# A change to a kernel

A Trainium2 kernel in Tile for eight cores. Each change is traced through the code before it is run; then its result is given, and at the end why.

## The inputs

From the reference program:

~~~python
kernel_name = 'mk_cond_seq_d1_seqx_r2_fb68ff'
~~~

The reference program's inputs, by name, type and shape, before any split over the cores:

~~~text
x: bfloat16 [64, 128, 512]
cond_2048: bfloat16 [64, 1024]
L0_cond_ln_g: bfloat16 [512]
L0_cond_ln_b: bfloat16 [512]
L0_cond_ada_w: bfloat16 [1536, 1024]
L0_cond_ada_b: bfloat16 [1536]
L0_cond_in_proj_w: bfloat16 [2048, 512]
L0_cond_conv_w: bfloat16 [1024, 4]
L0_cond_conv_b: bfloat16 [1024]
L0_cond_x_proj_w: bfloat16 [96, 1024]
L0_cond_dt_proj_w: bfloat16 [1024, 64]
L0_cond_dt_proj_b: bfloat16 [1024]
L0_cond_A_log: bfloat16 [1024, 16]
L0_cond_D_param: bfloat16 [1024]
L0_cond_out_proj_w: bfloat16 [512, 1024]
~~~

## The kernel

This version passes the check below. Lines that stand in the diff are not repeated here, as marked.

~~~python
# ... lines 1 to 3 stand in the diff
BF = mybir.dt.bfloat16
F32 = mybir.dt.float32
AF = mybir.ActivationFunctionType
# ... lines 7 to 17 stand in the diff
    nc = tc.nc
# ... lines 19 to 32 stand in the diff
        ones1 = big("ones1", [1, 256])
        inT = big("inT", [128, 4, 2048])
        outT = big("outT", [128, 8, 512])
        xpT = big("xpT", [128, 8, 96])
        dtT = big("dtT", [65, 1024])
        convd = big("convd", [128, 8, 5, 128])
        convb = big("convb", [1, 1024])
        Arep = big("Arep", [128, 1024])
        Srep = big("Srep", [128, 512])
        Trep = big("Trep", [128, 512])
        Grep = big("Grep", [128, 512])
# ... lines 44 to 145 stand in the diff
            nc.vector.tensor_tensor(Srep[:], sc1[:], lgr[:], ALU.mult)
# ... lines 147 to 334 stand in the diff
~~~

## The check

Each version is built for the chip and then run in the instruction-level simulator with its race detector on. The run must end, and the outputs must be finite and agree with the reference within bounds. A version can fail by a data race, a semaphore race, a deadlock, NaN or inf, wrong values, a read of memory that it has not written, or a refusal by the build. The simulator fills memory that was never written with NaN and refuses most reads of bytes that still belong to an earlier tile. Tile gives a tile its slot at its first write; tiles of one tag take their slots in the order in which the code first writes them, while other ready work may be reordered; a deadlock over slots is found when the kernel is built.

## Change 1, to the kernel above

~~~diff
--- before.py
+++ after.py
@@ -1,3 +1,4 @@
+from contextlib import ExitStack
 from concourse import mybir, bass
 from concourse.libnrt import PhysicalAddress, logical_to_physical_core_id, get_dma_mask_from_physical
 import concourse.tile as tile
@@ -7,11 +8,12 @@
 ALU = mybir.AluOpType
 ET = mybir.EngineType
 PSUM = bass.MemoryType.PSUM
+AX = mybir.AxisListType
+TS = 16
 TD = 32
 NCH = 128 // TD
-TS = 16
-SUBS = TD // TS
 TA = 4
+ND = 320
 def input_shard_spec():
     return {"x": (("core_a", "core_b", "hbm"), None, None), "cond_2048": (("core_a", "core_b", "hbm"), None)}
 def kernel(tc, ins, outs):
@@ -19,14 +21,16 @@
     out = outs[0]
     P = {k[len("L0_cond_"):]: v for k, v in ins.items() if k.startswith("L0_cond_")}
     x, cond = ins["x"], ins["cond_2048"]
-    pid = nc.partition_id()
-    recv = nc.dram_tensor("recv", [8, 128, 8 * 512], BF)
+    pid = nc.sync.partition_id()
+    recv = nc.dram_tensor("recv", [8, 8, 128, 512], BF)
     def dap(t, off, ap):
         return bass.AP(tensor=t, offset=off, ap=ap)
-    from contextlib import ExitStack
-    with ExitStack() as es:
+    es = ExitStack()
+    with es:
         cst = es.enter_context(tc.sbuf_pool(name="cst", bufs=1))
-        drp = es.enter_context(tc.tile_pool(name="drp", bufs=2, space=bass.MemoryType.DRAM))
+        wk = es.enter_context(tc.sbuf_pool(name="wk", bufs=2))
+        drp = es.enter_context(tc.tile_pool(name="drp", bufs=3, space=bass.MemoryType.DRAM))
+        pd = es.enter_context(tc.tile_pool(name="pd", bufs=2, space=PSUM))
         def big(name, shape, dt=BF):
             return cst.tile(shape, dt, name=name)
         ident = big("ident", [128, 128])
@@ -44,102 +48,91 @@
         msk = big("msk", [128, TS, 8, 16])
         sel = big("sel", [128, TS])
         bm = big("bm", [128, TS, 8])
-        obuf = big("obuf", [128, 8, 512])
+        bmt = big("bmt", [128, 8, 16])
         xall = big("xall", [128, 8, 512])
         mv = big("mv", [128, 8, 2], F32)
         rstd = big("rstd", [128, 8], F32)
-        for i in range(8):
-            nc.gpsimd.dma_start(out=xall[:, i], in_=x[:, i * TS:i * TS + TS, :])
-        for i in range(8):
-            st = cst.tile([128, 6], F32, name="st", bufs=2)
-            nc.vector.bn_stats(st[:], xall[:, i])
-            nc.vector.bn_aggr(mv[:, i], st[:])
-        nc.vector.tensor_scalar(rstd[:], mv[:, :, 1], 1e-5, None, ALU.add)
-        nc.scalar.activation(rstd[:], rstd[:], AF.Sqrt)
-        nc.vector.reciprocal(rstd[:], rstd[:])
-        with tc.sbuf_pool(name="ld", bufs=1) as ld, tc.tile_pool(name="pw", bufs=4, space=PSUM) as pw:
+        def pdt():
+            return pd.tile([128, 512], F32, name="pdt")
+        def pdb():
+            return pd.tile([128, 1024], BF, name="pdb", tag="pdt")
+        with tc.sbuf_pool(name="ld", bufs=1) as ld, tc.tile_pool(name="pw", bufs=2, space=PSUM) as pw:
             crep = ld.tile([128, 1024], BF, name="crep")
-            nc.sync.dma_start(out=crep[:], in_=dap(cond, 0, [[1024, 8], [0, 16], [1, 1024]]))
-            adan = ld.tile([128, 12, 1024], BF, name="adan")
-            nc.sync.dma_start(out=adan[:], in_=P["ada_w"][:, :].rearrange("(o p) d -> p o d", p=128))
-            inn = ld.tile([128, 16, 512], BF, name="inn")
-            nc.scalar.dma_start(out=inn[:], in_=P["in_proj_w"][:, :].rearrange("(o p) d -> p o d", p=128))
-            outn = ld.tile([128, 4, 1024], BF, name="outn")
-            nc.scalar.dma_start(out=outn[:], in_=P["out_proj_w"][:, :].rearrange("(o p) d -> p o d", p=128))
-            xpn = ld.tile([96, 1024], BF, name="xpn")
-            nc.sync.dma_start(out=xpn[:], in_=P["x_proj_w"][:, :])
-            dtn = ld.tile([128, 8, 64], BF, name="dtn")
-            nc.sync.dma_start(out=dtn[:], in_=P["dt_proj_w"][:, :].rearrange("(o p) d -> p o d", p=128))
-            nc.sync.dma_start(out=dtT[64:65, :], in_=P["dt_proj_b"][:].unsqueeze(0))
-            nc.sync.dma_start(out=convb[:], in_=P["conv_b"][:].unsqueeze(0))
-            coef = ld.tile([128, 8, 5], BF, name="coef")
-            nc.sync.dma_start(out=coef[:, :, 0:4], in_=P["conv_w"][:, :].rearrange("(o p) k -> p o k", p=128))
-            nc.sync.dma_start(out=coef[:, :, 4:5], in_=P["D_param"][:].rearrange("(o p) -> p o", p=128).unsqueeze(2))
-            alog = ld.tile([128, 8, 16], BF, name="alog")
-            nc.sync.dma_start(out=alog[:], in_=P["A_log"][:, :].rearrange("(o p) k -> p o k", p=128))
+            nc.scalar.dma_start(out=crep[:], in_=dap(cond, 0, [[1024, 8], [0, 16], [1, 1024]]))
+            adaT = ld.tile([128, 8, 1536], BF, name="adaT")
+            for k in range(8):
+                nc.sync.dma_start_transpose(out=adaT[:, k], in_=P["ada_w"][:, 128 * k:128 * k + 128])
+            for i in range(8):
+                nc.gpsimd.dma_start(out=xall[:, i], in_=x[:, i * TS:i * TS + TS, :])
+            for k in range(4):
+                nc.sync.dma_start_transpose(out=inT[:, k], in_=P["in_proj_w"][:, 128 * k:128 * k + 128])
             adab = ld.tile([1, 1536], BF, name="adab")
-            nc.sync.dma_start(out=adab[:], in_=P["ada_b"][:].unsqueeze(0))
+            nc.scalar.dma_start(out=adab[:], in_=P["ada_b"][:].unsqueeze(0))
             lgr = ld.tile([128, 512], BF, name="lgr")
             lbr = ld.tile([128, 512], BF, name="lbr")
-            nc.sync.dma_start(out=lgr[:], in_=dap(P["ln_g"], 0, [[0, 128], [1, 512]]))
-            nc.sync.dma_start(out=lbr[:], in_=dap(P["ln_b"], 0, [[0, 128], [1, 512]]))
+            nc.scalar.dma_start(out=lgr[:], in_=dap(P["ln_g"], 0, [[0, 128], [1, 512]]))
+            nc.scalar.dma_start(out=lbr[:], in_=dap(P["ln_b"], 0, [[0, 128], [1, 512]]))
+            coef = ld.tile([128, 8, 5], BF, name="coef")
+            nc.scalar.dma_start(out=coef[:, :, 0:4], in_=P["conv_w"][:, :].rearrange("(o p) k -> p o k", p=128))
+            nc.scalar.dma_start(out=coef[:, :, 4:5], in_=P["D_param"][:].rearrange("(o p) -> p o", p=128).unsqueeze(2))
+            nc.scalar.dma_start(out=convb[:], in_=P["conv_b"][:].unsqueeze(0))
+            dtn = ld.tile([128, 8, 64], BF, name="dtn")
+            nc.scalar.dma_start(out=dtn[:], in_=P["dt_proj_w"][:, :].rearrange("(o p) d -> p o d", p=128))
+            nc.scalar.dma_start(out=dtT[64:65, :], in_=P["dt_proj_b"][:].unsqueeze(0))
+            alog = ld.tile([128, 8, 16], BF, name="alog")
+            nc.scalar.dma_start(out=alog[:], in_=P["A_log"][:, :].rearrange("(o p) k -> p o k", p=128))
+            xpn = ld.tile([96, 1024], BF, name="xpn")
+            nc.scalar.dma_start(out=xpn[:], in_=P["x_proj_w"][:, :])
+            for k in range(8):
+                nc.sync.dma_start_transpose(out=outT[:, k], in_=P["out_proj_w"][:, 128 * k:128 * k + 128])
             nc.gpsimd.memset(ident[:], 1.0)
             nc.gpsimd.affine_select(out=ident[:], in_=ident[:], compare_op=ALU.is_equal, fill=0.0, base=0,
                                     pattern=[[-1, 128]], channel_multiplier=1)
             nc.gpsimd.memset(ones1[:], 1.0)
+            for m in range(8):
+                for k in range(5):
+                    eng = nc.vector if (m * 5 + k) % 3 else nc.gpsimd
+                    eng.tensor_tensor(convd[:, m, k], ident[:], coef[:, m, k:k + 1].broadcast_to([128, 128]), ALU.mult)
             nc.gpsimd.memset(msk[:], 1.0)
             nc.gpsimd.affine_select(out=msk[:], in_=msk[:], compare_op=ALU.is_equal, fill=0.0, base=0,
                                     pattern=[[-1, TS], [-16, 8], [0, 16]], channel_multiplier=1)
             self_ = ld.tile([128, TS], F32, name="self_")
-            nc.vector.tensor_reduce(self_[:], msk[:, :, :, 0], mybir.AxisListType.X, ALU.add)
+            nc.vector.tensor_reduce(self_[:], msk[:, :, :, 0], AX.X, ALU.add)
             nc.vector.tensor_copy(sel[:], self_[:])
-            nc.gpsimd.memset(bm[:], 1.0)
-            nc.gpsimd.affine_select(out=bm[:], in_=bm[:], compare_op=ALU.is_ge, fill=0.0, base=0,
-                                    pattern=[[0, TS], [-16, 8]], channel_multiplier=1)
-            nc.gpsimd.affine_select(out=bm[:], in_=bm[:], compare_op=ALU.is_ge, fill=0.0, base=15,
-                                    pattern=[[0, TS], [16, 8]], channel_multiplier=-1)
-            nc.gpsimd.tensor_tensor(convd[:].rearrange("p m k j -> p (m k) j"),
-                                    ident[:].unsqueeze(1).broadcast_to([128, 40, 128]),
-                                    coef[:].rearrange("p m k -> p (m k)").unsqueeze(2).broadcast_to([128, 40, 128]),
-                                    ALU.mult)
-            ev = [0]
-            def evac(o, i):
-                ev[0] += 1
-                if ev[0] % 2:
-                    nc.vector.tensor_copy(o, i)
-                else:
-                    nc.scalar.copy(o, i)
-            def transposes(dst, blocks, rows=128):
+            for m_, pat in ((bm, [0, TS, 8]), (bmt, [8, 0, 16])):
+                p1 = [[0, TS], [-16, 8]] if m_ is bm else [[-16, 8], [0, 16]]
+                p2 = [[0, TS], [16, 8]] if m_ is bm else [[16, 8], [0, 16]]
+                nc.gpsimd.memset(m_[:], 1.0)
+                nc.gpsimd.affine_select(out=m_[:], in_=m_[:], compare_op=ALU.is_ge, fill=0.0, base=0,
+                                        pattern=p1, channel_multiplier=1)
+                nc.gpsimd.affine_select(out=m_[:], in_=m_[:], compare_op=ALU.is_ge, fill=0.0, base=15,
+                                        pattern=p2, channel_multiplier=-1)
+            def transposes(eng, dst, blocks, rows=128):
                 pt = pw.tile([128, 8, 128], BF, name="pt")
                 w = blocks[0].shape[0]
                 for i, b in enumerate(blocks):
                     nc.tensor.transpose(pt[0:rows, i, 0:w], b, ident[0:w, 0:w])
-                evac(dst, pt[0:rows, 0:len(blocks), 0:w])
-            aexp = ld.tile([128, 8, 16], BF, name="aexp")
-            aexf = ld.tile([128, 8, 16], F32, name="aexf")
-            nc.scalar.activation(aexf[:], alog[:], AF.Exp)
-            nc.vector.tensor_scalar(aexp[:], aexf[:], -1.0, None, ALU.mult)
-            ar = ld.tile([128, 8, 8, 16], BF, name="ar")
-            nc.vector.tensor_copy(ar[:], aexp[:].unsqueeze(2).broadcast_to([128, 8, 8, 16]))
-            transposes(Arep[:].rearrange("p (m d) -> p m d", m=8), [ar[:, m].rearrange("p b n -> p (b n)") for m in range(8)])
-            for k in range(4):
-                for h in range(2):
-                    transposes(inT[:, k, 1024 * h:1024 * h + 1024].rearrange("p (m d) -> p m d", m=8),
-                               [inn[:, 8 * h + m, 128 * k:128 * k + 128] for m in range(8)])
+                if eng is nc.vector:
+                    eng.tensor_copy(dst, pt[0:rows, 0:len(blocks), 0:w])
+                else:
+                    eng.copy(dst, pt[0:rows, 0:len(blocks), 0:w])
             csil = ld.tile([128, 1024], BF, name="csil")
             nc.scalar.activation(csil[:], crep[:], AF.Silu)
             cT = ld.tile([128, 8, 128], BF, name="cT")
-            transposes(cT[:], [csil[:, 128 * k:128 * k + 128] for k in range(8)])
-            adaT = ld.tile([128, 8, 12, 128], BF, name="adaT")
+            transposes(nc.vector, cT[:], [csil[:, 128 * k:128 * k + 128] for k in range(8)])
+            pa = pw.tile([128, 3, 512], F32, name="pa", bufs=1)
             for k in range(8):
-                transposes(adaT[:, k, 0:8], [adan[:, o, 128 * k:128 * k + 128] for o in range(8)])
-                transposes(adaT[:, k, 8:12], [adan[:, o, 128 * k:128 * k + 128] for o in range(8, 12)])
-            pa = pw.tile([128, 3, 512], F32, name="pa", bufs=1)
-            for j in range(3):
-                for k in range(8):
-                    nc.tensor.matmul(pa[:, j], cT[:, k], adaT[:, k, 4 * j:4 * j + 4].rearrange("p a b -> p (a b)"),
-                                     start=k == 0, stop=False)
+                for j in (1, 0, 2):
+                    nc.tensor.matmul(pa[:, j], cT[:, k], adaT[:, k, 512 * j:512 * j + 512], start=k == 0, stop=False)
+            for j in (1, 0, 2):
                 nc.tensor.matmul(pa[:, j], ones1[:, 0:128], adab[:, 512 * j:512 * j + 512], start=False, stop=True)
+            for i in range(8):
+                st = cst.tile([128, 6], F32, name="st", bufs=2)
+                nc.vector.bn_stats(st[:], xall[:, i])
+                nc.vector.bn_aggr(mv[:, i], st[:])
+            nc.vector.tensor_scalar(rstd[:], mv[:, :, 1], 1e-5, None, ALU.add)
+            nc.scalar.activation(rstd[:], rstd[:], AF.Sqrt)
+            nc.vector.reciprocal(rstd[:], rstd[:])
             sc1 = ld.tile([128, 512], F32, name="sc1")
             tmp = ld.tile([128, 512], F32, name="tmp")
             nc.vector.tensor_scalar(sc1[:], pa[:, 1], 1.0, None, ALU.add)
@@ -147,188 +140,288 @@
             nc.vector.tensor_tensor(tmp[:], sc1[:], lbr[:], ALU.mult)
             nc.vector.tensor_tensor(Trep[:], tmp[:], pa[:, 0], ALU.add)
             nc.scalar.copy(Grep[:], pa[:, 2])
-            transposes(xpT[:], [xpn[:, 128 * k:128 * k + 128] for k in range(8)])
-            transposes(dtT[0:64, :].rearrange("p (m d) -> p m d", m=8), [dtn[:, m] for m in range(8)], rows=64)
-            for k in range(8):
-                transposes(outT[:, k].rearrange("p (m d) -> p m d", m=4),
-                           [outn[:, m, 128 * k:128 * k + 128] for m in range(4)])
-        wk = es.enter_context(tc.sbuf_pool(name="wk", bufs=2))
-        ap_ = es.enter_context(tc.sbuf_pool(name="ap", bufs=5))
-        gp = es.enter_context(tc.sbuf_pool(name="gp", bufs=6))
-        pd = es.enter_context(tc.tile_pool(name="pd", bufs=2, space=PSUM))
-        ph = es.enter_context(tc.tile_pool(name="ph", bufs=2, space=PSUM))
-        py = es.enter_context(tc.tile_pool(name="py", bufs=1, space=PSUM))
-        def pdt():
-            return pd.tile([128, 512], F32, name="pdt")
-        def pdb():
-            return pd.tile([128, 1024], BF, name="pdb", tag="pdt")
+            transposes(nc.scalar, xpT[:], [xpn[:, 128 * k:128 * k + 128] for k in range(8)])
+            transposes(nc.scalar, dtT[0:64, :].rearrange("p (m d) -> p m d", m=8), [dtn[:, m] for m in range(8)], rows=64)
+            aexp = ld.tile([128, 8, 16], BF, name="aexp")
+            aexf = ld.tile([128, 8, 16], F32, name="aexf")
+            nc.scalar.activation(aexf[:], alog[:], AF.Exp)
+            nc.vector.tensor_scalar(aexp[:], aexf[:], -1.0, None, ALU.mult)
+            ar = ld.tile([128, 8, 8, 16], BF, name="ar")
+            nc.vector.tensor_copy(ar[:], aexp[:].unsqueeze(2).broadcast_to([128, 8, 8, 16]))
+            transposes(nc.vector, Arep[:].rearrange("p (m d) -> p m d", m=8),
+                       [ar[:, m].rearrange("p b n -> p (b n)") for m in range(8)])
         xin_prev = [None]
+        blocks = {}
         def dense(c):
-            xnT = wk.tile([128, 4, 8, TD], BF, name="xnT")
-            xts = []
-            for s in range(SUBS):
-                t0 = c * TD + s * TS
-                i = c * SUBS + s
-                xt = xall[:, i]
-                xts.append(xt)
+            xhs = []
+            for s in range(2):
+                i = 2 * c + s
                 xh = wk.tile([128, 512], BF, name="xh")
-                nc.vector.tensor_scalar(xh[:], xt, mv[:, i, 0:1], rstd[:, i:i + 1], ALU.subtract, ALU.mult)
-                nc.gpsimd.tensor_tensor(xh[:], xh[:], Srep[:], ALU.mult)
-                nc.gpsimd.tensor_tensor(xh[:], xh[:], Trep[:], ALU.add)
-                pt = pdb()
+                nc.vector.tensor_scalar(xh[:], xall[:, i], mv[:, i, 0:1], rstd[:, i:i + 1], ALU.subtract, ALU.mult)
+                nc.vector.tensor_tensor(xh[:], xh[:], Srep[:], ALU.mult)
+                xhs.append(xh)
+                yield
+            xnT = wk.tile([128, 4, 2, 128], BF, name="xnT")
+            for s in range(2):
+                pt = pdt()
                 for k in range(4):
-                    nc.tensor.transpose(pt[:, 128 * k:128 * k + 128], xh[:, 128 * k:128 * k + 128], ident[:])
-                nc.scalar.copy(xnT[:, :, :, s * TS:s * TS + TS],
-                               pt[:, 0:512].rearrange("p (k b t) -> p k b t", k=4, b=8))
-            xin = wk.tile([128, 8, 8, TD + 3], BF, name="xin")
-            sz = wk.tile([128, 8, 8, TD], BF, name="sz")
-            u = wk.tile([128, 8, 8, TD], BF, name="u")
+                    ks = slice(128 * k, 128 * k + 128)
+                    nc.tensor.matmul(pt[:, ks], xhs[s][:, ks], ident[:], start=k == 0, stop=False, skip_group_check=True)
+                    nc.tensor.matmul(pt[:, ks], Trep[:, ks], ident[:], start=False, stop=k == 3, skip_group_check=True)
+                nc.scalar.copy(xnT[:, :, s], pt[:].rearrange("p (k t) -> p k t", k=4))
+                yield
+            xin = wk.tile([128, 8, 2, 8, TS + 3], BF, name="xin")
+            sz = wk.tile([128, 8, 2, 128], BF, name="sz", bufs=3)
+            u = wk.tile([128, 8, 2, 128], BF, name="u")
             if c == 0:
-                nc.gpsimd.memset(xin[:, :, :, 0:3], 0.0)
+                nc.gpsimd.memset(xin[:, :, 0, :, 0:3], 0.0)
             else:
-                nc.gpsimd.tensor_copy(xin[:, :, :, 0:3], xin_prev[0][:, :, :, TD:TD + 3])
+                nc.gpsimd.tensor_copy(xin[:, :, 0, :, 0:3], xin_prev[0][:, :, 1, :, TS:TS + 3])
             xin_prev[0] = xin
-            NT = 8 * TD
-            G = 512 // NT
-            for m in range(0, 16, G):
+            for m in range(0, 16, 2):
                 pp = pdt()
-                for g in range(G):
+                for g in range(2):
                     for k in range(4):
-                        nc.tensor.matmul(pp[:, g * NT:g * NT + NT], inT[:, k, 128 * (m + g):128 * (m + g) + 128],
-                                         xnT[:, k].rearrange("p b t -> p (b t)"), start=k == 0, stop=k == 3)
-                pv = pp[:].rearrange("p (g b t) -> p g b t", g=G, b=8)
+                        nc.tensor.matmul(pp[:, g * 256:g * 256 + 256], inT[:, k, 128 * (m + g):128 * (m + g) + 128],
+                                         xnT[:, k].rearrange("p s t -> p (s t)"), start=k == 0, stop=k == 3)
+                    if g == 0:
+                        yield
                 if m < 8:
-                    nc.vector.tensor_copy(xin[:, m:m + G, :, 3:3 + TD], pv)
+                    nc.scalar.copy(xin[:, m:m + 2, :, :, 3:3 + TS].rearrange("p g s b t -> p g (s b) t"),
+                                   pp[:].rearrange("p (g q t) -> p g q t", g=2, t=TS))
                 else:
-                    nc.scalar.activation(sz[:, m - 8:m - 8 + G], pv, AF.Silu)
-            for m in range(0, 8, G):
+                    nc.scalar.activation(sz[:, m - 8:m - 6], pp[:].rearrange("p (g s t) -> p g s t", g=2, s=2), AF.Silu)
+                if m == 6:
+                    nc.gpsimd.tensor_copy(xin[:, :, 1, :, 0:3], xin[:, :, 0, :, TS:TS + 3])
+                yield
+            for m in range(0, 8, 2):
                 pp = pdt()
-                for g in range(G):
-                    o = pp[:, g * NT:g * NT + NT]
+                for g in range(2):
+                    o = pp[:, g * 256:g * 256 + 256]
                     for k in range(4):
-                        nc.tensor.matmul(o, convd[:, m + g, k], xin[:, m + g, :, k:k + TD], start=k == 0, stop=False)
-                    nc.tensor.matmul(o, convb[:, 128 * (m + g):128 * (m + g) + 128], ones1[:, 0:NT], start=False, stop=True)
-                nc.scalar.activation(u[:, m:m + G], pp[:].rearrange("p (g b t) -> p g b t", g=G, b=8), AF.Silu)
+                        nc.tensor.matmul(o, convd[:, m + g, k],
+                                         xin[:, m + g, :, :, k:k + TS].rearrange("p s b t -> p (s b) t"),
+                                         start=k == 0, stop=False)
+                    nc.tensor.matmul(o, convb[:, 128 * (m + g):128 * (m + g) + 128], ones1[:], start=False, stop=True)
+                    if g == 0:
+                        yield
+                nc.scalar.activation(u[:, m:m + 2], pp[:].rearrange("p (g s t) -> p g s t", g=2, s=2), AF.Silu)
+                yield
             pr = pdt()
             for k in range(8):
-                nc.tensor.matmul(pr[0:64, 0:NT], xpT[:, k, 0:64], u[:, k].rearrange("p b t -> p (b t)"),
+                nc.tensor.matmul(pr[0:64, 0:256], xpT[:, k, 0:64], u[:, k].rearrange("p s t -> p (s t)"),
                                  start=k == 0, stop=k == 7)
-            dr = wk.tile([65, 8, TD], BF, name="dr")
+            dr = wk.tile([65, 2, 128], BF, name="dr")
             nc.gpsimd.memset(dr[64:65], 1.0)
-            nc.scalar.copy(dr[0:64], pr[0:64, 0:NT].rearrange("p (b t) -> p b t", b=8))
-            res = []
-            for s in range(SUBS):
-                ts = slice(s * TS, s * TS + TS)
-                us = wk.tile([128, 8, 8, TS], BF, name="us")
-                nc.gpsimd.tensor_copy(us[:], u[:, :, :, ts])
-                drs = wk.tile([65, 8, TS], BF, name="drs")
-                nc.gpsimd.tensor_copy(drs[:], dr[:, :, ts])
+            nc.scalar.copy(dr[0:64], pr[0:64, 0:256].rearrange("p (s t) -> p s t", s=2))
+            yield
+            dts, dus = [], []
+            for s in range(2):
                 dt = wk.tile([128, 1024], BF, name="dt")
                 for j in range(2):
                     pp = pdt()
-                    nc.tensor.matmul(pp[:], drs[:].rearrange("p b t -> p (b t)"), dtT[:, 512 * j:512 * j + 512],
-                                     start=True, stop=True)
+                    nc.tensor.matmul(pp[:], dr[:, s], dtT[:, 512 * j:512 * j + 512], start=True, stop=True)
                     nc.scalar.activation(dt[:, 512 * j:512 * j + 512], pp[:], AF.Softplus)
                 scr = drp.tile([8, TS, 1024], BF, name="scr")
                 nc.sync.dma_start(out=scr[:, :, :].rearrange("b t d -> (b t) d"), in_=dt[:])
+                blocks[2 * c + s] = dict(scr=scr, sz=sz, u=u, s=s)
+                dts.append(dt)
+                yield
+            for s in range(2):
+                R = blocks[2 * c + s]
                 ut = pdb()
                 for m in range(8):
-                    nc.tensor.transpose(ut[:, 128 * m:128 * m + 128], us[:, m].rearrange("p b t -> p (b t)"), ident[:])
-                du = wk.tile([128, 1024], BF, name="du", bufs=2 * SUBS)
-                nc.vector.tensor_tensor(du[:], ut[:], dt[:], ALU.mult)
+                    nc.tensor.transpose(ut[:, 128 * m:128 * m + 128], u[:, m, s], ident[:])
+                du = wk.tile([128, 1024], BF, name="du", bufs=4)
+                nc.vector.tensor_tensor(du[:], ut[:], dts[s][:], ALU.mult)
+                R["du"] = du
+                yield
                 pb = pdt()
                 for k in range(8):
-                    nc.tensor.matmul(pb[:, 0:32], us[:, k].rearrange("p b t -> p (b t)"), xpT[:, k, 64:96],
-                                     start=k == 0, stop=k == 7)
+                    nc.tensor.matmul(pb[:, 0:32], u[:, k, s], xpT[:, k, 64:96], start=k == 0, stop=k == 7)
                 bc = wk.tile([128, 32], BF, name="bc")
-                nc.vector.tensor_copy(bc[:], pb[:, 0:32])
-                Bs = wk.tile([128, TS, 8, 16], BF, name="Bs")
-                nc.vector.tensor_tensor(Bs[:].rearrange("p t b n -> p (t b) n"), msk[:].rearrange("p t b n -> p (t b) n"),
-                                        bc[:, 0:16].unsqueeze(1).broadcast_to([128, 8 * TS, 16]), ALU.mult)
+                nc.scalar.copy(bc[:], pb[:, 0:32])
+                yield
+                Bs = wk.tile([128, TS, 8, 16], BF, name="Bs", bufs=3)
+                for h in range(2):
+                    hs = slice(8 * h, 8 * h + 8)
+                    nc.vector.tensor_tensor(Bs[:, hs].rearrange("p t b n -> p (t b) n"),
+                                            msk[:, hs].rearrange("p t b n -> p (t b) n"),
+                                            bc[:, 0:16].unsqueeze(1).broadcast_to([128, 64, 16]), ALU.mult)
+                    if h == 0:
+                        yield
+                R["Bs"] = Bs
                 Cm = wk.tile([128, 8, 16], BF, name="Cm")
-                nc.vector.tensor_tensor(Cm[:], bmt[:], bc[:, 16:32].unsqueeze(1).broadcast_to([128, 8, 16]), ALU.mult)
+                nc.gpsimd.tensor_tensor(Cm[:], bmt[:], bc[:, 16:32].unsqueeze(1).broadcast_to([128, 8, 16]), ALU.mult)
+                cb = wk.tile([128, 16], F32, name="cb")
+                cb1 = wk.tile([128, 1], F32, name="cb1")
+                nc.vector.tensor_tensor(cb[:], bc[:, 0:16], bc[:, 16:32], ALU.mult)
+                nc.vector.tensor_reduce(cb1[:], cb[:], AX.X, ALU.add)
+                dcb = wk.tile([128, 128], BF, name="dcb", bufs=3)
+                nc.gpsimd.tensor_scalar(dcb[:], ident[:], cb1[:], None, ALU.mult)
+                R["dcb"] = dcb
+                yield
                 pc = pdt()
                 nc.tensor.matmul(pc[:, 0:TS], Cm[:].rearrange("p b n -> p (b n)"), sel[:], start=True, stop=True)
                 cc_ = wk.tile([128, TS], BF, name="cc_")
-                nc.vector.tensor_copy(cc_[:], pc[:, 0:TS])
-                Cb = wk.tile([128, TS, 8], BF, name="Cb")
-                nc.vector.tensor_tensor(Cb[:], bm[:], cc_[:].unsqueeze(2).broadcast_to([128, TS, 8]), ALU.mult)
-                cb = wk.tile([128, 16], F32, name="cb")
-                cb1 = wk.tile([128, 1], F32, name="cb1")
-                nc.vector.tensor_tensor(cb[:], bc[:, 0:16], bc[:, 16:32], ALU.mult)
-                nc.vector.tensor_reduce(cb1[:], cb[:], mybir.AxisListType.X, ALU.add)
-                dcb = wk.tile([128, 128], BF, name="dcb")
-                nc.vector.tensor_scalar(dcb[:], ident[:], cb1[:], None, ALU.mult)
-                res.append(dict(scr=scr, us=us, du=du, Bs=Bs, Cb=Cb, dcb=dcb, xt=xts[s], sz=sz, ts=ts))
-            return res
-        bmt = big("bmt", [128, 8, 16])
-        nc.gpsimd.memset(bmt[:], 1.0)
-        nc.gpsimd.affine_select(out=bmt[:], in_=bmt[:], compare_op=ALU.is_ge, fill=0.0, base=0,
-                                pattern=[[-16, 8], [0, 16]], channel_multiplier=1)
-        nc.gpsimd.affine_select(out=bmt[:], in_=bmt[:], compare_op=ALU.is_ge, fill=0.0, base=15,
-                                pattern=[[16, 8], [0, 16]], channel_multiplier=-1)
-        Hprev = [None, None]
-        def block(i, R):
-            Y = py.tile([128, 8, 8, TS], F32, name="Y")
-            for m in range(8):
-                ym = Y[:, m].rearrange("p b t -> p (b t)")
-                nc.tensor.matmul(ym, convd[:, m, 4], R["us"][:, m].rearrange("p b t -> p (b t)"),
-                                 start=m % 4 == 0, stop=False, skip_group_check=True)
+                nc.scalar.copy(cc_[:], pc[:, 0:TS])
+                Cb = wk.tile([128, TS, 8], BF, name="Cb", bufs=3)
+                nc.gpsimd.tensor_tensor(Cb[:], bm[:], cc_[:].unsqueeze(2).broadcast_to([128, TS, 8]), ALU.mult)
+                R["Cb"] = Cb
+                yield
+        ap_ = es.enter_context(tc.sbuf_pool(name="ap", bufs=4))
+        gp = es.enter_context(tc.sbuf_pool(name="gp", bufs=6))
+        ph = es.enter_context(tc.tile_pool(name="ph", bufs=2, space=PSUM))
+        py = es.enter_context(tc.tile_pool(name="py", bufs=1, space=PSUM))
+        ats = {}
+        def decay_load(q):
+            i, r = divmod(q * TA, TS)
+            at = ap_.tile([128, TA, 1024], BF, name="at")
+            nc.sync.dma_start(out=at[:], in_=blocks[i]["scr"][:, r:r + TA, :].rearrange("b t d -> b (t d)")
+                              .unsqueeze(1).broadcast_to([8, 16, TA * 1024]))
+            ats[q] = at
+        def decay_mul(q, h):
+            at = ats[q]
+            r = slice(2 * h, 2 * h + 2)
+            nc.vector.tensor_tensor(at[:, r, 0:ND], at[:, r, 0:ND], Arep[:, 0:ND].unsqueeze(1).broadcast_to([128, 2, ND]), ALU.mult)
+            nc.gpsimd.tensor_tensor(at[:, r, ND:1024], at[:, r, ND:1024],
+                                    Arep[:, ND:1024].unsqueeze(1).broadcast_to([128, 2, 1024 - ND]), ALU.mult)
+        def decay_exp(q, r):
+            nc.scalar.activation(ats[q][:, r], ats[q][:, r], AF.Exp)
+        H = [None, None]
+        g = {}
+        Y = {}
+        ypend = []
+        def inject(t, j):
+            i, tl = divmod(t, TS)
+            R = blocks[i]
+            h = ph.tile([128, 512], F32, name="H%d" % j)
+            nc.tensor.matmul(h[:], R["Bs"][:, tl].rearrange("p b n -> p (b n)"), R["du"][:, 512 * j:512 * j + 512],
+                             start=True, stop=t == 0)
+            return h
+        def carry(t, j, h):
+            nc.tensor.matmul(h[:], ident[:], g[t][:, 512 * j:512 * j + 512], start=False, stop=True)
+        def ydiag(i, half):
+            R = blocks[i]
+            if half == 0:
+                Y[i] = py.tile([128, 8, 8, TS], F32, name="Y")
+            for m in range(4 * half, 4 * half + 4):
+                ym = Y[i][:, m].rearrange("p b t -> p (b t)")
+                nc.tensor.matmul(ym, convd[:, m, 4], R["u"][:, m, R["s"]], start=m % 4 == 0, stop=False, skip_group_check=True)
                 nc.tensor.matmul(ym, R["du"][:, 128 * m:128 * m + 128], R["dcb"][:], start=False, stop=False,
                                  skip_group_check=True)
-            at = None
-            for tl in range(TS):
-                t = i * TS + tl
-                if tl % TA == 0:
-                    at = ap_.tile([128, TA, 1024], BF, name="at")
-                    nc.sync.dma_start(out=at[:], in_=R["scr"][:, tl:tl + TA, :].rearrange("b t d -> b (t d)")
-                                      .unsqueeze(1).broadcast_to([8, 16, TA * 1024]))
-                    nv = 2
-                    for q in range(TA):
-                        eng = nc.vector if q < 2 else nc.gpsimd
-                        eng.tensor_tensor(at[:, q], at[:, q], Arep[:], ALU.mult)
-                    nc.scalar.activation(at[:], at[:], AF.Exp)
-                first = t == 0
-                g = None if first else gp.tile([128, 1024], BF, name="g")
-                for j in range(2):
-                    js = slice(512 * j, 512 * j + 512)
-                    H = ph.tile([128, 512], F32, name="H%d" % j)
-                    nc.tensor.matmul(H[:], R["Bs"][:, tl].rearrange("p b n -> p (b n)"), R["du"][:, js],
-                                     start=True, stop=first)
-                    if not first:
-                        nc.vector.tensor_tensor(g[:, js], Hprev[j][:], at[:, tl % TA, js], ALU.mult)
-                        nc.tensor.matmul(H[:], ident[:], g[:, js], start=False, stop=True)
-                    Hprev[j] = H
-                if not first:
-                    for m in range(8):
-                        nc.tensor.matmul(Y[:, m, :, tl], g[:, 128 * m:128 * m + 128], R["Cb"][:, tl],
-                                         start=False, stop=tl == TS - 1 and m % 4 == 3, skip_group_check=True)
-            yg = wk.tile([128, 8, 8, TS], BF, name="yg")
-            nc.vector.tensor_tensor(yg[:], Y[:], R["sz"][:, :, :, R["ts"]], ALU.mult)
+        def ystep(t):
+            i, tl = divmod(t, TS)
+            for m in range(8):
+                nc.tensor.matmul(Y[i][:, m, :, tl], g[t][:, 128 * m:128 * m + 128], blocks[i]["Cb"][:, tl],
+                                 start=False, stop=tl == TS - 1 and m % 4 == 3, skip_group_check=True)
+            del g[t]
+        def finish_block(i):
+            R = blocks[i]
+            yg = wk.tile([128, 8, 128], BF, name="yg")
+            for half in range(2):
+                ms = slice(4 * half, 4 * half + 4)
+                nc.vector.tensor_tensor(yg[:, ms], Y[i][:, ms].rearrange("p m b t -> p m (b t)"),
+                                        R["sz"][:, ms, R["s"]], ALU.mult)
+            yield
+            if i < 7:
+                ydiag(i + 1, 0)
+                yield
+                ydiag(i + 1, 1)
+                yield
             po = pdt()
             for k in range(8):
-                nc.tensor.matmul(po[:], yg[:, k].rearrange("p b t -> p (b t)"), outT[:, k], start=k == 0, stop=k == 7)
-            o1 = wk.tile([128, 512], F32, name="o1")
+                nc.tensor.matmul(po[:], yg[:, k], outT[:, k], start=k == 0, stop=k == 7)
+                if k == 3:
+                    yield
+            o1 = wk.tile([128, 512], BF, name="o1")
+            ob = wk.tile([128, 512], BF, name="ob", bufs=3)
             nc.vector.tensor_tensor(o1[:], po[:], Grep[:], ALU.mult)
-            nc.vector.tensor_tensor(obuf[:, i], o1[:], R["xt"], ALU.add)
-        for c in range(NCH):
-            rs = dense(c)
-            for s in range(SUBS):
-                block(c * SUBS + s, rs[s])
-        with tc.collective(replica_groups=[list(range(8))], shared_outs=[recv[:, :, :]], sems=1) as cc:
-            (sem,) = cc.sems
+            (nc.gpsimd if i < 7 else nc.vector).tensor_tensor(ob[:], o1[:], xall[:, i], ALU.add)
+            yield
+            nc.sync.dma_start(out=out[0:8, TS * i:TS * i + TS, :], in_=ob[:])
             for arm in tc.SwitchCoreId([ET.Pool], n=128):
                 r = arm.logical % 8
                 base = arm.logical - r
                 phys0 = logical_to_physical_core_id(base, arm.node_id_4)
                 pa0 = PhysicalAddress.from_phys(phys0, node_id=arm.node_id_4)
                 mask = get_dma_mask_from_physical(int(arm) % 128, phys0)
-                cc.remote_dma(recv[r], obuf[:].rearrange("p i e -> p (i e)"), remote_sem=sem, pid=pa0.pnc,
-                              routing_id=pa0.rid, dma_engine_mask=mask)
-                if r == 0:
-                    cc.wait_inc(sem, 96, acquire=[recv[:, :, :]])
-        with tc.If(pid == 0):
-            for r in range(8):
-                for b in range(8):
-                    nc.sync.dma_start(out=out[8 * r + b].rearrange("(i t) e -> t i e", t=TS),
-                                      in_=recv[r, 16 * b:16 * b + 16].rearrange("t (i e) -> t i e", i=8))
+                if r:
+                    cc.remote_dma(recv[i, r], ob[:], remote_sem=cc.sems[i], pid=pa0.pnc, routing_id=pa0.rid,
+                                  dma_engine_mask=mask)
+                else:
+                    if i == 0:
+                        cc.wait_entry_barrier(synchronizes=[])
+                    cc.wait_inc(cc.sems[i], 80, acquire=[recv[i]])
+            yield
+        def collect(i):
+            nc.sync.dma_start(out=out[8:64, TS * i:TS * i + TS, :],
+                              in_=recv[i, 1:8].rearrange("r (b t) e -> (r b) (t e)", b=8), cond=pid == 0)
+        for _ in dense(0):
+            pass
+        for q in range(3):
+            decay_load(q)
+        for q in range(2):
+            for h in range(2):
+                decay_mul(q, h)
+        for r in range(TA):
+            decay_exp(0, r)
+        ydiag(0, 0)
+        ydiag(0, 1)
+        NQ = 128 // TA
+        with tc.collective(replica_groups=[list(range(8))], shared_outs=[recv[:, :, :, :]], sems=8) as cc, \
+                tc.manual_schedule(engines={ET.PE, ET.Activation, ET.DVE, ET.Pool, ET.SP}):
+            den = dense(1)
+            fin = None
+            H = [inject(0, 0), inject(0, 1)]
+            for t in range(128):
+                i, tl = divmod(t, TS)
+                q, r = divmod(t, TA)
+                if t:
+                    g[t] = gp.tile([128, 1024], BF, name="g")
+                Hn = [None, None]
+                for j in range(2):
+                    js = slice(512 * j, 512 * j + 512)
+                    if t:
+                        nc.vector.tensor_tensor(g[t][:, js], H[j][:], ats[q][:, r, js], ALU.mult)
+                        carry(t, j, Hc[j])
+                    cur = Hc[j] if t else H[j]
+                    H[j] = cur
+                    if t < 127:
+                        Hn[j] = inject(t + 1, j)
+                    if j == 0:
+                        if ypend and Y.get(ypend[0] // TS) is not None:
+                            ystep(ypend.pop(0))
+                    else:
+                        if len(ypend) > 1 and Y.get(ypend[0] // TS) is not None:
+                            ystep(ypend.pop(0))
+                if t:
+                    ypend.append(t)
+                Hc = Hn
+                if r == 0 and q + 3 < NQ:
+                    decay_load(q + 3)
+                if q + 2 < NQ and r in (1, 3):
+                    decay_mul(q + 2, r // 2)
+                if q + 1 < NQ:
+                    decay_exp(q + 1, r)
+                if tl == 0 and i:
+                    while ypend and ypend[0] // TS == i - 1:
+                        ystep(ypend.pop(0))
+                    fin = finish_block(i - 1)
+                elif fin is not None:
+                    if next(fin, "end") == "end":
+                        fin = None
+                if tl == 12 and i >= 1:
+                    collect(i - 1)
+                if den is not None:
+                    for _ in range(2):
+                        if next(den, "end") == "end":
+                            den = None
+                            break
+                if t % TD == TD - 6 and t // TD + 2 < NCH:
+                    den = dense(t // TD + 2)
+            while ypend:
+                ystep(ypend.pop(0))
+            for _ in finish_block(7):
+                pass
+            collect(7)
~~~

### Trace

1. Inventory, in diff order.
- Header: `AX`, `ND = 320`; `SUBS` goes. `recv` becomes [8, 8, 128, 512]; `pid` comes from sync.
- Pools: `wk` and `pd` open early, `drp` has `bufs=3`, `bmt` moves up, `obuf` goes.
- Setup: `dma_start_transpose` fills `adaT`, `inT`, `outT`; `pw` drops to 2 slots; `pa` order is 1, 0, 2.
- `dense` becomes a generator; layout is [.., s, b, t]; `Trep` is added through PE.
- `decay_load/mul/exp`, `inject`, `carry`, `ydiag`, `ystep`, `finish_block` replace `block`.
- Sending is per block, with 8 semaphores and waits of 80; `collect` copies under `cond=pid == 0`.
- The main loop runs under `manual_schedule` on five engines.

2. PSUM banks. In setup: `pd` 2 + `pt` 2 (8*128*2 B = 2 KiB each) + `pa` 3 = 7. Later: `pd` 2 + `H0`, `H1` with 2 slots each = 4 + `Y` 1024 fp32 = 4 KiB = 2, total 8. `pw` closes before `ph` and `py` open. The space fits.

3. Transposed loads. `ada_w[:, 128k:128k+128]` is [1536, 128] into `adaT[:, k]` [128, 1536], bf16, destination SBUF. All three groups issue from sync, so there is one transpose stream; the Trainium skill's DMA page demands serialising transposes against one another only across streams. `ident` is written before `convd` and `transposes` read it.

4. Is the `Trep` addition right? `matmul(pt[:, ks], xhs[s][:, ks], ident[:], start=k == 0)` gives xh transposed, then the `Trep` matmul accumulates. At k = 1 the bits of those columns were cleared by k = 0's start, so xh overwrites and `Trep` adds. Correct.

5. H slots. At t = 0 `inject(0, j)` fills slot 0 and `inject(1, j)` slot 1. At t = 1 DVE reads H of 0 into `g[1]`, `carry` finishes H of 1, and `inject(2, j)` takes slot 0 after that read. At t = 127 no injection follows. The chain closes.

6. `at` slots (4). At q, r = 0, `decay_load(q + 3)` takes the slot of q − 1, whose last reader is `g[4q-1]`, already issued. Multiplies for q + 2 occur at r = 1 (h = 0) and r = 3 (h = 1); exponentials for q + 1 at each r. For q = 0: loads 0, 1, 2 and multiplies 0, 1 precede the loop. Correct.

7. Does `dense` arrive in time? The segments number 41: 2 xh, 2 xnT, 16 projection, 8 convolution, 1 dr, 2 dt, 10 for the last loop. `dense(1)` starts at t = 0 with two segments a step; `scr` of block 2 comes in segment 30, t = 14, and `decay_load(8)` comes at t = 20. `dense(2)` starts at t = 27, with segment 30 at t = 41; `decay_load(16)` comes at t = 52.

8. Slot reuse in `dense(2)`. `Bs` of block 5 (segment 39, t = 46) takes the slot of block 2, whose last read `inject(47, j)` is issued earlier at t = 46. `Cb` of block 5 (segment 41, t = 47) takes that of block 2, whose last reader `ystep(47)` is issued on PE at t = 48. Does PE need later Pool work to reach it? `g[48]` uses `ats[12]`, multiplied during q = 10, so PE and DVE proceed and Pool only stalls. No cycle.

9. Semaphore count 80 against the old 96. The old sum included core 0's own send. If that is 16, seven peers bring 80, which three sends of 16 and four of 8 would give. The two constants are consistent; the mask lines are not shown in value. Each block has its own semaphore, and `acquire=[recv[i]]` ties it to `collect(i)`, which is issued at `tl == 12`, after the send segment at about tl = 6.

10. Order of `ydiag` and `ystep` at a block edge. `ydiag(i, 0)` sets `Y[i]` and writes m 0 to 3, the first bank. `ydiag(i, 1)` writes m 4 to 7, the second bank, with `start=m % 4 == 0`. `ystep` writes all of `for m in range(8)` with `start=False`, and is gated only by `Y.get(ypend[0] // TS) is not None`. Can `ystep` run between the halves?

11. By hand. For block 0 both halves precede the loop. At t = 16: j = 0 pops 15; 16 is appended; `fin = finish_block(0)` is created, not advanced. At t = 17: `Y.get(1)` is None; 17 is appended; the first segment reads `Y[0]` into `yg`. At t = 18: still None during the j loop; 18 is appended; the second segment runs `ydiag(1, 0)`, and `Y[1]` now exists.

12. At t = 19 the j loop runs before `next(fin, "end")`. `ypend` is [16, 17, 18] and `Y.get(1)` is set, so j = 0 issues `ystep(16)` and j = 1, with length 2, issues `ystep(17)`. Only then does the third segment issue `ydiag(1, 1)`. Under `manual_schedule` PE keeps this order, and the PSUM writes land in issue order by the Trainium skill's PSUM page.

13. Consequence on the second bank of `Y[1]`. `py` has one slot, so it holds `Y[0]`'s sums, and the last writes there, `ystep(15)`, left the bits set. `ystep(16)` at m = 4 with `start=False` therefore adds onto old data: it reads bytes which the new tile has not written and which still hold `Y[0]`. The Trainium skill's PSUM page says a matmul without `first_mm` adds where the bit is set. Then `ydiag(1, 1)` starts at m = 4, clears the whole bank's bits and overwrites m 4 to 7, so the contributions of t = 16 and 17 to channels 512 to 1023 are lost.

14. A middle trip and the last. At t = 64 the same pattern puts `ystep(64)` and `ystep(65)` at t = 67 before `ydiag(4, 1)`. At t = 112 it loses 112 and 113 of block 7. Seven blocks are hit on every schedule.

15. Weighing. The certain fault is `ystep` into the half of `Y` not yet begun. It is met first as an accumulation onto another tile's bytes at t = 19, which the simulator should refuse. If that accumulation is not treated as a read, the outcome becomes finite values lacking two carried terms per block in half of the channels, whose visibility depends on the gate and the bounds. The forecast is a refused read, with wrong values as the next possibility.

Verdict before the run: it reads memory that it has not written, or goes out of bounds (chance of passing: 17 in 100).

### Result

The version read memory that it had not written, or went out of bounds.

~~~text
concourse.bass_interp.WorkerFailure: Worker process crashed during simulation: 1 (exit code 1), 2 (exit code 1), 3 (exit code 1), 4 (exit code 1), 5 (exit code 1), 6 (exit code 1), 7 (exit code 1), 8 (exit code 1)
Worker 1 raised RuntimeError: Attempt to read data for psum tensor Y_1236 (id: 94) accessed memory that's potentially conflicting with
- Y_645 (line 307, id: 31)
(The other workers' errors are in this exception's `raised`, and on stderr.)
~~~

## Trying a fix

Steps 12 and 13 found it: `Y_1236` is block 1's tile at `ystep(16)`, m = 4; `Y_645` (line 307) is block 0's tile, still owning that bank. `ydiag(1, 1)` must precede any `ystep`; dropping the yield between the halves makes the existing `Y.get` gate true for both banks.

~~~diff
--- before.py
+++ after.py
@@ -327,5 +327,4 @@
             if i < 7:
                 ydiag(i + 1, 0)
-                yield
                 ydiag(i + 1, 1)
                 yield
~~~

Both halves are now issued at tl = 2, before the first gated `ystep` at tl = 3, for all seven later blocks. Slots of `g` are unaffected: `ystep` keeps its times, and at most four of six are live. The send moves one step earlier, still before `collect` at tl = 12. No space is added. The untested risks are the count 80, the entry barrier and the guarded copies, which the crash at block 1 may have hidden. Chance of passing: 77 in 100.

The patched version passed the check.

The pass confirms that issuing both halves together cures the fault; it was not run on a chip. It gives up one yield per boundary: the two halves can no longer have other work issued between them, and every later segment moves one step earlier. A gate on the second half would keep the split. "must precede any `ystep`" is too wide: `ystep(1)` to `ystep(15)` belong to block 0 and rightly come first.

## Why change 1 failed

The Trainium skill's PSUM page gives the rule: a matmul without `first_mm` adds where the bit is set, and a later `first_mm` clears the whole bank's bits, so each bank needs its opening write before the first accumulation into it, and `ystep` accumulates into both. Before the change all eight m were written ahead of the step loop. On a chip (not run) blocks 1 to 7 would each lose two terms in channels 512 to 1023.

The trace in hindsight. The forecast was right, by the right cause. Steps 10 to 13 decided it.

The result settles step 15's doubt: the accumulation is refused as a read. Step 9's split of 80 into "three sends of 16 and four of 8" was a guess, since the mask's values are not printed; the patched version keeps the 80 and passes. The lost terms of step 13 were not observed, since the run stopped at the refused read.

To carry over. When a change issues the opening writes of a PSUM tile's banks separately, check that no accumulating matmul reaches a bank before that bank's opening write. Where one step accumulates into all the banks, its gate must open after the last opening write and not merely once the tile exists. Run the interleaving by hand across the first tile boundary.
